# A change to a kernel

A Trainium2 kernel in raw Bass. Each change is traced through the code before it is run; then its result is given, and at the end why.

## The inputs

From the reference program:

~~~python
kernel_name = 'mk_xattn_ffn_d2_seqx_r4_0dbe17'
~~~

The reference program's inputs, by name, type and shape:

~~~text
x: float32 [8, 256, 512]
ctx_2048: float32 [8, 256, 512]
mask_SxS2_bc0: bool [256, 256]
mask_BxS2_bk0: bool [8, 256]
L0_xattn_Wq: float32 [512, 512]
L0_xattn_bq: float32 [512]
L0_xattn_Wk: float32 [128, 512]
L0_xattn_bk: float32 [128]
L0_xattn_Wv: float32 [128, 512]
L0_xattn_bv: float32 [128]
L0_xattn_Wo: float32 [512, 512]
L0_xattn_bo: float32 [512]
L0_ffn_w1: float32 [2048, 512]
L0_ffn_g1: float32 [512]
L0_ffn_w2: float32 [2048, 512]
L0_ffn_g2: float32 [512]
L0_ffn_w3: float32 [512, 2048]
L0_ffn_g3: float32 [2048]
L1_xattn_gamma: float32 []
L1_ffn_w_gate_up: float32 [4096, 512]
L1_ffn_w_down: float32 [512, 2048]
~~~

## The kernel

This version passes the check below. Parts that the changes do not touch are left out, as marked.

~~~python
from contextlib import ExitStack
from itertools import islice
import concourse.bass as bass
from concourse import mybir
ALU = mybir.AluOpType
ACT = mybir.ActivationFunctionType
AX = mybir.AxisListType
F32 = mybir.dt.float32
BF16 = mybir.dt.bfloat16
U8 = mybir.dt.uint8
P = 128
BATCH, SEQ, D = 8, 256, 512
TOKENS = BATCH * SEQ
DC = D // P
ST = SEQ // P
HEADS, GROUPS, HD = 32, 8, 16
SHARE = HEADS // GROUPS
KV = GROUPS * HD
FF = 2048
FC = FF // P
HEADS1 = 8
HD1 = SEQ // HEADS1
LN_EPS = 1e-5
RMS_EPS = 1e-8
ROUND = 12582912.0
MASKED = -1e30
DMA = 16
# ... lines 28 to 31 left out
def need(engine, semaphore, value):
    if isinstance(value, int) and value <= 0:
        return
    engine.wait_ge(semaphore, value)
def hold(engine, semaphore, value, engine_steps):
    need(engine, semaphore, value)
    if not isinstance(value, int):
        engine.sem_inc(engine_steps, 1)
class Chain:
    def __init__(self, engine, semaphore, base=0, steps=None):
        self.engine, self.semaphore, self.base, self.steps, self.count = engine, semaphore, base, steps, 0
    def link(self, instruction):
        self.count += 1
        instruction.then_inc(self.semaphore, 1)
        hold(self.engine, self.semaphore, self.base + self.count, self.steps)
# ... lines 47 to 50 left out
        sb = lambda name, shape, dt: ctx.enter_context(nc.sbuf_tensor(name, shape, dt))
# ... lines 52 to 58 left out
        cols, at = {}, 0
# ... lines 60 to 111 left out
def build_masked_attention(nc, io, keep, x_in, x_out):
    MU = 4 * GROUPS
# ... lines 114 to 119 left out
    with ExitStack() as ctx:
        sb = lambda name, shape, dt: ctx.enter_context(nc.sbuf_tensor(name, shape, dt))
        xz = sb("a_xz", [P, ST, D], F32)
        z = sb("a_z", [P, ST, D], F32)
        xr = sb("a_xr", [P, ST, D], F32)
        bn = sb("a_bn", [P, ST, 6], F32)
        mv = sb("a_mv", [P, ST, 2], F32)
# ... lines 127 to 154 left out
        sc = sb("a_scalars", [P, 24, 3], F32)
        X = ctx.enter_context(nc.psum_tensor("a_psX", [P, 4, 512], F32))
# ... lines 157 to 166 left out
        at = 0
# ... lines 168 to 179 left out
        def run(engine, project, inputs, maxima, attend, total):
# ... lines 181 to 185 left out
            def step(b, par, kind, ahead=2):
                if ahead == 2:
                    inputs(b + 2)
                attend(b, par, b + 1 if ahead else None, kind)
                project(b + 2 if ahead == 2 else None, par, b + 1 if ahead else None, b)
# ... lines 191 to 201 left out
        def max_units(e):
            at = lambda e: MU * (min(max(e, M0), M1) - M0) // (M1 - M0)
            return range(at(e), at(e + 1))
        @block.sync
        def _(sp):
# ... lines 207 to 213 left out
            def load(r, kind):
                hold(sp, s["tern_used"], 3 * r, s["steps"])
                column = (r if kind == "sum" else r - ROUNDS) * TU
                sp.dma_start(tern[:], io["w123"].rearrange("p (j n) -> p j n", j=3)[:, :, bass.ds(column, TU)])\
                    .then_inc(s["tern_loaded"], DMA)
# ... lines 219 to 283 left out
                g.tensor_tensor(rstd[:], ve[:], keep["half"][:, 0:ST], ALU.pow).then_inc(s["rstd_done"], 1)
# ... lines 285 to 295 left out
        def _(act):
# ... lines 297 to 323 left out
            def attend(b, par, n, kind):
                for e in range(EG):
                    for u in (2 * e, 2 * e + 1):
                        act.wait_ge(s["score_units"], EU * b + u + 1)
                        need(act, s["pv_done"], DC * b + e // 4 - 1)
                        act.activation(pr[:, e % 8, 2 * (u % 2):2 * (u % 2) + 2, :],
                                       B[:, u % 2, :].rearrange("p (h t) -> p h t", h=2), ACT.Exp,
                                       scale=HD ** -0.5).then_inc(s["exp_done"], 1)
                    for k, j in round_at(kind, e, "round"):
                        r = rounds(b, kind)[k]
                        act.wait_ge(s["tern_loaded"], (r + 1) * DMA)
                        act.activation(tern[:, j, :], tern[:, j, :], ACT.Tanh,
                                       scale=keep["inv_mean"][:, j:j + 1]).then_inc(s["tanh_done"], 1)
# ... lines 337 to 344 left out
        def _(dve):
# ... lines 346 to 408 left out
                        v.tensor_tensor(xr[:, t, :], X[:, 2 + t, :], xr[:, t, :], ALU.add).then_inc(s["x_updated"], 1)
# ... lines 410 to 461 left out
            def total():
                ch = Chain(dve, s["scalar_chain"])
# ... lines 464 to 469 left out
                v.tensor_scalar(sc[:, 6, :], mean, 0.25, None, ALU.is_ge).then_inc(s["ln_in"], 1)
                ch.link(v.tensor_tensor(sc[:, 7, :], mean, mean, ALU.mult))
                ch.link(v.tensor_scalar(sc[:, 8, :], sc[:, 7, :], 1.0 / 13, 1.0 / 11, ALU.mult, ALU.add))
                at = 8
# ... lines 474 to 484 left out
                ch.link(v.tensor_scalar(keep["level"][:], sc[:, 23, :], 1.0 / 127, None, ALU.mult))
            def project_and_read(n, par, m, b):
# ... lines 487 to 491 left out
                if isinstance(b, int) and b == 1:
                    dve.wait_ge(s["total_done"], 1)
                    v.tensor_scalar(sc[:, 0, :], TOT, 1.0 / (D * FF), None, ALU.mult).then_inc(s["total_read"], 1)
# ... lines 495 to 497 left out
        def _(pe):
            halves = (("w_hi", 0), ("w_hi", 1), ("w_lo", 0))
            def project(n, par, m, b):
                if n is not None:
# ... lines 502 to 504 left out
                    for t in range(ST):
                        for c in range(DC):
                            dst = X[:, 2 + c // 2, (c % 2) * SEQ + t * P:(c % 2) * SEQ + (t + 1) * P]
                            last = pe.transpose(dst, z[:, t, c * P:(c + 1) * P], keep["ident"][:])
                    last.then_inc(s["zt_done"], 1)
                if m is not None:
                    hold(pe, s["m_split"], 2 * (m + 1), s["steps"])
                    pe.transpose(X[:, 1, :].bitcast(BF16)[:, 0:P], m2[:].rearrange("p a n -> p (a n)"),
                                 keep["ident_bf"][:]).then_inc(s["mt_done"], 1)
# ... lines 514 to 555 left out
            def max_unit(n, par, u):
                grp, qt, pair = u // 4, (u // 2) % 2, u % 2
                if u == 0:
                    pe.wait_ge(s["stacked"], (n + 1) * 7 * DMA)
                    need(pe, s["x_updated"], ST * (n - 1))
                    if isinstance(n, int) and n < 2:
                        pe.wait_ge(s["init"], 10)
                if u >= 4:
                    pe.wait_ge(s["max_done"], MU * n + u - 3)
                for j in range(2):
# ... lines 566 to 568 left out
                    last = pe.matmul(X[:, u % 4, j * SEQ:(j + 1) * SEQ], qs[par][0:K_MAX, h, qt * P:(qt + 1) * P],
# ... lines 570 to 574 left out
            def scores(b, par, e):
                grp, kt = e // 2, e % 2
                for pair in range(2):
# ... lines 578 to 580 left out
                    pe.matmul(B[:, u % 2, :], keep["ident_bf"][:], keep["mask_k"][:, kt].rearrange("p a q -> p (a q)"),
# ... lines 582 to 599 left out
                    last.then_inc(s["pv_done"], 1)
            def attend(b, par, n, kind):
                pe.wait_ge(s["shift_loaded"], (b + 1) * DMA)
                scores(b, par, 0)
                for e in range(EG):
                    if e + 1 < EG:
                        scores(b, par, e + 1)
                    if n is not None:
                        for u in max_units(e):
                            max_unit(n, 1 - par, u)
                    weigh(b, par, e)
            run(pe, project, lambda n: None, maxima, attend, lambda: None)
# ... lines 612 to 902 stand in the diff
    EG = 2 * QT
    WU = 3 * DC * FF // BATCH
    WP = 3
    with ExitStack() as ctx:
        sb = lambda name, shape, dt: ctx.enter_context(nc.sbuf_tensor(name, shape, dt))
        xz = sb("c_xz", [P, ST, D], F32)
        z = sb("c_z", [P, ST, D], F32)
        xr = sb("c_xr", [P, ST, D], F32)
        z_hi = sb("c_z_hi", [P, ST, D], BF16)
        z_lo = sb("c_z_lo", [P, ST, D], BF16)
        cn = sb("c_ctx", [P, ST, D], F32)
        c_hi = sb("c_ctx_hi", [P, ST, D], BF16)
        c_lo = sb("c_ctx_lo", [P, ST, D], BF16)
        bn = sb("c_bn", [P, ST, 6], F32)
        mv = sb("c_mv", [P, ST, 2], F32)
# ... lines 918 to 930 left out
        A = ctx.enter_context(nc.psum_tensor("c_psA", [P, 2, 512], F32))
        B = ctx.enter_context(nc.psum_tensor("c_psB", [P, 2, 512], F32))
        O = ctx.enter_context(nc.psum_tensor("c_psO", [P, 2, 512], F32))
        S = ctx.enter_context(nc.psum_tensor("c_psS", [P, 2, 512], F32))
        names = ("xz_loaded ctx_loaded v_loaded xr_loaded gamma_loaded bn_done mv_done ve_done rstd_done z_ready z_hi z_lo "
                 "c_hi c_lo q_out k_out stacked0 stacked1 max_units max_done m_split mt_done mt_copied mt_out shift_loaded "
                 "score_units exp_done pv_done recip_done ret_done x_updated stored stage_loaded stage_hi stage_lo init steps").split()
        s = {n: ctx.enter_context(nc.semaphore("c_" + n)) for n in names}
        stacked = [s["stacked0"], s["stacked1"]]
        block = ctx.enter_context(nc.Block())
        K1 = 3 * HD1
        def run(engine, first, attend):
            first()
            attend(0, 0, 1, 2)
            attend(1, 1, 2, 3)
            with engine.Fori(0, (BATCH - 4) // 2) as i:
                attend(2 * i + 2, 0, 2 * i + 3, 2 * i + 4)
                attend(2 * i + 3, 1, 2 * i + 4, 2 * i + 5)
            attend(BATCH - 2, 0, BATCH - 1, None)
            attend(BATCH - 1, 1, None, None)
# ... lines 951 to 953 left out
        def _(sp):
            def loads(n):
                hold(sp, s["z_ready"], n * ST, s["steps"])
                sp.dma_start(xz[:], x_in[bass.ds(n * SEQ, SEQ), :].rearrange("(t p) d -> p t d", p=P))\
                    .then_inc(s["xz_loaded"], DMA)
# ... lines 959 to 991 left out
            def store(b):
                hold(sp, s["x_updated"], ST * (b + 1), s["steps"])
                sp.dma_start(x_out[bass.ds(b * SEQ, SEQ), :].rearrange("(t p) d -> p t d", p=P), xr[:])\
                    .then_inc(s["stored"], DMA)
# ... lines 996 to 1007 left out
            def attend(b, par, n, m):
# ... lines 1009 to 1014 left out
                sp.dma_start(stage[:], io["w_last"][:, bass.ds(b * WU, WU)]).then_inc(s["stage_loaded"], DMA)
# ... lines 1016 to 1023 left out
                sp.dma_start(xr[:], x_in[bass.ds(b * SEQ, SEQ), :].rearrange("(t p) d -> p t d", p=P))\
                    .then_inc(s["xr_loaded"], DMA)
# ... lines 1026 to 1030 left out
            sp.wait_ge(s["stored"], BATCH * DMA)
        @block.gpsimd
        def _(pool):
            g = nc.gpsimd
            def context(n):
                need(pool, s["k_out"], n * 2 * DMA)
                pool.wait_ge(s["c_hi"], n + 1)
                g.tensor_tensor(c_lo[:], cn[:], c_hi[:], ALU.subtract).then_inc(s["c_lo"], 1)
            def inputs(n):
                hold(pool, s["mv_done"], ST * (n + 1), s["steps"])
                g.tensor_scalar(ve[:], mv[:, :, 1], LN_EPS, None, ALU.add).then_inc(s["ve_done"], 1)
                pool.wait_ge(s["ve_done"], n + 1)
                g.tensor_tensor(rstd[:], ve[:], keep["half"][:, 0:ST], ALU.pow).then_inc(s["rstd_done"], 1)
            def low(n):
                need(pool, s["q_out"], n * 2 * DMA)
                pool.wait_ge(s["z_hi"], n + 1)
                g.tensor_tensor(z_lo[:], z[:], z_hi[:], ALU.subtract).then_inc(s["z_lo"], 1)
# ... lines 1048 to 1055 left out
            def update(b, quad):
                hold(pool, s["ret_done"], 2 * b + quad + 1, s["steps"])
                hold(pool, s["xr_loaded"], (b + 1) * DMA, s["steps"])
                g.tensor_tensor(xr[:, quad, :], ret[:], xr[:, quad, :], ALU.add).then_inc(s["x_updated"], 1)
# ... lines 1060 to 1127 left out
        def _(dve):
# ... lines 1129 to 1137 left out
            def scale(n):
# ... lines 1139 to 1200 left out
        def _(pe):
            def maximum(n, par, quad, u):
                at = MQ * (2 * n + quad)
# ... lines 1204 to 1267 left out
def build_gated_ffn(nc, io, keep, x_in, out):
    CT = 4
    NCH = TOKENS // (CT * P)
    with ExitStack() as ctx:
        sb = lambda name, shape, dt: ctx.enter_context(nc.sbuf_tensor(name, shape, dt))
        xz = sb("d_xz", [P, CT, D], F32)
        z = sb("d_z", [P, CT, D], F32)
        xr = sb("d_xr", [P, CT, D], F32)
        bn = sb("d_bn", [P, CT, 6], F32)
        mv = sb("d_mv", [P, CT, 2], F32)
# ... lines 1278 to 1280 left out
        silu = sb("d_silu", [P, 2, 512], F32)
# ... lines 1282 to 1284 left out
        DN = ctx.enter_context(nc.psum_tensor("d_psD", [P, CT, 512], F32))
# ... lines 1286 to 1293 left out
        def run(engine, prepare, transpose, step):
            prepare(0)
            transpose(0)
            step(0, True)
            with engine.Fori(1, NCH - 1) as c:
                step(c, True)
            step(NCH - 1, False)
        @block.sync
        def _(sp):
            def rows(dram, c):
                return dram[bass.ds(c * CT * P, CT * P), :].rearrange("(t p) d -> p t d", p=P)
            def prepare(c):
                hold(sp, s["z_ready"], CT * c, s["steps"])
                sp.dma_start(xz[:], rows(x_in, c)).then_inc(s["xz_loaded"], DMA)
            def step(c, ahead):
                if ahead:
                    prepare(c + 1)
                hold(sp, s["stored"], c * DMA, s["steps"])
                sp.dma_start(xr[:], rows(x_in, c)).then_inc(s["xr_loaded"], DMA)
                hold(sp, s["x_updated"], CT * (c + 1), s["steps"])
                sp.dma_start(rows(out, c), xr[:]).then_inc(s["stored"], DMA)
# ... lines 1315 to 1317 left out
        def _(pool):
            g = nc.gpsimd
            def prepare(c):
                hold(pool, s["mv_done"], CT * (c + 1), s["steps"])
                g.tensor_scalar(ve[:], mv[:, :, 1], LN_EPS, None, ALU.add).then_inc(s["ve_done"], 1)
                pool.wait_ge(s["ve_done"], c + 1)
                g.tensor_tensor(rstd[:], ve[:], keep["half"][:, 0:CT], ALU.pow).then_inc(s["rstd_done"], 1)
# ... lines 1325 to 1327 left out
            def transpose(c):
                for k in range(DC):
                    act.wait_ge(s["zt_done"], DC * c + k + 1)
                    act.activation(zt[0][:, k, :], GU[:, k, :], ACT.Copy).then_inc(s["zt_hi"], 1)
            def step(c, ahead):
                def high(i):
                    act.wait_ge(s["h_done"], FC * c + i + 1)
                    if i == 0:
                        need(act, s["d_done"], CT * c)
                    act.activation(ht[0][:, i, :], h[:, i % 2, :], ACT.Copy).then_inc(s["h_hi"], 1)
                for i in range(FC):
                    act.wait_ge(s["g_done"], FC * c + i + 1)
                    need(act, s["h_done"], FC * c + i - 1)
                    act.activation(silu[:, i % 2, :], GU[:, i % 2, :], ACT.Silu).then_inc(s["silu_done"], 1)
                    if i >= 1:
                        high(i - 1)
                high(FC - 1)
                if ahead:
                    transpose(c + 1)
# ... lines 1347 to 1350 left out
            def prepare(c):
                dve.wait_ge(s["xz_loaded"], (c + 1) * DMA)
                need(dve, s["rstd_done"], c)
                for t in range(CT):
                    v.bn_stats(bn[:, t, :], xz[:, t, :]).then_inc(s["bn_done"], 1)
                for t in range(CT):
                    hold(dve, s["bn_done"], CT * c + t + 1, s["steps"])
                    v.bn_aggr(mv[:, t, :], bn[:, t, :]).then_inc(s["mv_done"], 1)
                dve.wait_ge(s["rstd_done"], c + 1)
                need(dve, s["zt_done"], DC * c)
                dve.wait_ge(s["mv_done"], CT * (c + 1))
                for t in range(CT):
                    v.tensor_scalar(z[:, t, :], xz[:, t, :], mv[:, t, 0:1], rstd[:, t:t + 1],
                                    ALU.subtract, ALU.mult).then_inc(s["z_ready"], 1)
            def transpose(c):
                for k in range(DC):
                    dve.wait_ge(s["zt_hi"], DC * c + k + 1)
                    v.tensor_tensor(zt[1][:, k, :], GU[:, k, :], zt[0][:, k, :], ALU.subtract).then_inc(s["zt_lo"], 1)
# ... lines 1369 to 1388 left out
                    v.tensor_tensor(xr[:, t, :], DN[:, t, :], xr[:, t, :], ALU.add).then_inc(s["x_updated"], 1)
# ... lines 1390 to 1392 left out
            def transpose(c):
                pe.wait_ge(s["z_ready"], CT * (c + 1))
                need(pe, s["silu_done"], FC * c)
                need(pe, s["h_done"], FC * c)
                for k in range(DC):
                    for t in range(CT):
                        last = pe.transpose(GU[:, k, t * P:(t + 1) * P], z[:, t, k * P:(k + 1) * P], keep["ident"][:])
                    last.then_inc(s["zt_done"], 1)
# ... lines 1401 to 1425 left out
        sb = lambda name, shape, dt: ctx.enter_context(nc.sbuf_tensor(name, shape, dt))
        keep = {
            "ident": sb("ident", [P, P], F32), "ident_bf": sb("ident_bf", [P, P], BF16),
            "ones": sb("ones", [P, P], F32), "half": sb("minus_half", [P, 4], F32),
            "round": sb("round_bias", [P, 1], F32),
            "inv_mean": sb("inv_mean", [P, 3], F32), "level": sb("level", [P, 3], F32),
        }
# ... lines 1433 to 1490 left out
~~~

## The check

Each version is built for the chip and then run in the instruction-level simulator with its race detector on. The run must end, and the outputs must be finite and agree with the reference within bounds. A version can fail by a data race, a semaphore race, a deadlock, NaN or inf, wrong values, a read of memory that it has not written, or a refusal by the build. The simulator fills memory that was never written with NaN and refuses most reads of bytes that still belong to an earlier tile.

## Change 1, to the kernel above

~~~diff
--- before.py
+++ after.py
@@ -612,291 +612,343 @@
 def build_ternary_ffn(nc, io, keep, x_in, x_out):
     NT = TOKENS // P
     NF = FF // 512
+    RING, RU = 10, 4
+    CHUNKS = [("x", 0, 0), ("x", 0, 1)]
+    for t in range(NT + 2):
+        CHUNKS += [("h", t - 2, i) for i in range(NF) if t >= 2]
+        CHUNKS += [("x", t + 1, j) for j in range(2) if t + 1 < NT]
+    AT = {c: k for k, c in enumerate(CHUNKS)}
+    TAKEN = {c: (c[2] % 2, sum(1 for d in CHUNKS[:k + 1] if d[2] % 2 == c[2] % 2)) for k, c in enumerate(CHUNKS)}
     with ExitStack() as ctx:
         sb = lambda name, shape, dt: ctx.enter_context(nc.sbuf_tensor(name, shape, dt))
-        xz = sb("b_xz", [P, D], F32)
-        xr = sb("b_xr", [P, D], F32)
+        xt = sb("b_x", [P, RING, D], F32)
         g12 = sb("b_g12", [P, 2, D], F32)
         g3 = sb("b_g3", [P, FF], F32)
-        bn = sb("b_bn", [P, 6], F32)
-        mv = sb("b_mv", [P, 2], F32)
-        u = sb("b_u", [P, 2, D], F32)
-        um = sb("b_u_rounded", [P, 2, D], F32)
-        xq = sb("b_xq", [P, 2, D], BF16)
-        xqt = sb("b_xq_t", [P, 2, DC, P], BF16)
-        amax = sb("b_amax", [P, 2], F32)
-        sc = sb("b_scalars", [P, 8], F32)
-        sc2 = sb("b_scalars2", [P, 2, 2], F32)
-        kx = sb("b_kx", [P, 2], F32)
-        dqx = sb("b_dqx", [P, 2], F32)
-        dqx_now = sb("b_dqx_now", [P, 2], F32)
+        bn = sb("b_bn", [P, RU, 6], F32)
+        mv = sb("b_mv", [P, RU, 2], F32)
+        u = sb("b_u", [P, RU, 2, D], F32)
+        amax = sb("b_amax", [P, RU, 2], F32)
+        cx = sb("b_chain_x", [P, 8, 2], F32)
+        cx2 = sb("b_chain_x2", [P, 3, 2, 2], F32)
+        kx = sb("b_kx", [P, RU, 2], F32)
+        dqx = sb("b_dqx", [P, RU, 2], F32)
+        um = sb("b_u_rounded", [P, 2, 2, D], F32)
+        xqt = sb("b_xq_t", [P, 2, 2, DC * P], BF16)
         silu = sb("b_silu", [P, 2, 512], F32)
         h = sb("b_h", [P, NF, 512], F32)
-        sq = sb("b_sq", [P, 2, 512], F32)
-        ssq = sb("b_ssq", [P, NF], F32)
-        u3 = sb("b_u3", [P, NF, 512], F32)
-        am3 = sb("b_am3", [P, NF], F32)
-        red = sb("b_red", [P, 2], F32)
-        sc3 = sb("b_scalars3", [P, 8], F32)
-        k3 = sb("b_k3", [P, 1], F32)
-        dq3 = sb("b_dq3", [P, 1], F32)
-        dq3_now = sb("b_dq3_now", [P, 1], F32)
-        hm = sb("b_h_rounded", [P, FF], F32)
-        hq = sb("b_hq", [P, FF], BF16)
-        hqt = sb("b_hq_t", [P, FC, P], BF16)
-        minus = sb("b_minus_one", [P, 2], F32)
+        sq = sb("b_sq", [P, 2, 512], BF16)
+        ssq = sb("b_ssq", [P, 2, NF], F32)
+        u3 = sb("b_u3", [P, 2, NF, 512], F32)
+        am3 = sb("b_am3", [P, 2, 2], F32)
+        red = sb("b_red", [P, 2, 2], F32)
+        ch = sb("b_chain_h", [P, 4], F32)
+        k3 = sb("b_k3", [P, 2], F32)
+        dq3 = sb("b_dq3", [P, 4], F32)
+        hm = sb("b_h_rounded", [P, 2, FF], F32)
+        hqt = sb("b_hq_t", [P, 2, FC * P], BF16)
+        minus = sb("b_minus_one", [P, 4], F32)
+        unround = sb("b_minus_round", [P, 1], F32)
         G = ctx.enter_context(nc.psum_tensor("b_psG", [P, 2, 512], F32))
         V = ctx.enter_context(nc.psum_tensor("b_psV", [P, 2, 512], F32))
-        TX = ctx.enter_context(nc.psum_tensor("b_psTX", [P, 2, DC, P], BF16))
-        TH = ctx.enter_context(nc.psum_tensor("b_psTH", [P, 2, FC // 2, P], BF16))
+        T = ctx.enter_context(nc.psum_tensor("b_psT", [P, 3, 512], F32))
         DN = ctx.enter_context(nc.psum_tensor("b_psD", [P, 512], F32))
-        names = ("g_loaded xz_loaded xr_loaded bn_done mv_done u_done amax_done pool_x kx_done dqx_done xq_rounded xq_done tx_done "
-                 "xqt_done g_done v_done silu_done h_done ssq_done u3_done am3_done red_done pool_h h_scaled "
-                 "h_rounded hq_done th_done hqt_act hqt_dve d_done x_updated stored dqx_taken dq3_taken init steps").split()
+        names = ("g_loaded x_loaded0 x_loaded1 x_loaded2 x_loaded3 bn_done mv_done u_done amax_done pool_x kx_done um_done filled taken_act taken_dve g_done "
+                 "v_done silu_done h_done ssq_done u3_done am3_done red_done pool_h k3_done hm_done d_done x_updated "
+                 "stored init").split()
         s = {n: ctx.enter_context(nc.semaphore("b_" + n)) for n in names}
+        loaded = [s[f"x_loaded{i}"] for i in range(4)]
+        taken = [s["taken_act"], s["taken_dve"]]
         block = ctx.enter_context(nc.Block())
         w = keep["w123t"]
         w12 = [w[:, j].rearrange("p (k n) -> p k n", k=DC) for j in range(2)]
         w3 = w[:, 2].rearrange("p (i n) -> p i n", i=FC)
-        def run(engine, prepare, quantise, step):
-            prepare(0)
-            quantise(0)
-            prepare(1)
-            step(0, False, 2)
-            with engine.Fori(1, NT - 2) as t:
-                step(t, True, 2)
-            step(NT - 2, True, 1)
-            step(NT - 1, True, 0)
-            step(NT, True, -1)
+        NX, NH = 13, 4
         @block.sync
         def _(sp):
+            def load(t):
+                need(sp, loaded[t % 4], t // 4 * DMA)
+                sp.dma_start(xt[:, t % RING, :], x_in[t * P:(t + 1) * P, :]).then_inc(loaded[t % 4], DMA)
+            load(0)
+            load(1)
             for j in range(2):
                 sp.dma_start(g12[:, j, :], io[f"g{j + 1}"].partition_broadcast(P)).then_inc(s["g_loaded"], DMA)
+            load(2)
+            load(3)
             sp.dma_start(g3[:], io["g3"].partition_broadcast(P)).then_inc(s["g_loaded"], DMA)
-            def prepare(t):
-                hold(sp, s["u_done"], 2 * t, s["steps"])
-                sp.dma_start(xz[:], x_in[bass.ds(t * P, P), :]).then_inc(s["xz_loaded"], DMA)
-            def step(t, before, ahead):
-                if before:
-                    hold(sp, s["x_updated"], t, s["steps"])
-                    sp.dma_start(x_out[bass.ds((t - 1) * P, P), :], xr[:]).then_inc(s["stored"], DMA)
-                    if ahead >= 0:
-                        hold(sp, s["stored"], t * DMA, s["steps"])
-                if ahead >= 0:
-                    sp.dma_start(xr[:], x_in[bass.ds(t * P, P), :]).then_inc(s["xr_loaded"], DMA)
-                if ahead >= 2:
-                    prepare(t + 2)
-            def order(t, before, ahead):
-                if ahead >= 2:
-                    prepare(t + 2)
-                step(t, before, min(ahead, 1))
-            run(sp, prepare, lambda t: None, order)
+            for t in range(4, RING):
+                load(t)
+            for t in range(NT):
+                sp.wait_ge(s["x_updated"], t + 1)
+                sp.dma_start(x_out[t * P:(t + 1) * P, :], xt[:, t % RING, :]).then_inc(s["stored"], DMA)
+                if t + RING < NT:
+                    sp.wait_ge(s["stored"], (t + 1) * DMA)
+                    load(t + RING)
             sp.wait_ge(s["stored"], NT * DMA)
         @block.gpsimd
         def _(pool):
             g = nc.gpsimd
+            def x_chain(p):
+                at = NX * (p // 2)
+                own = slice(p % RU, p % RU + 2)
+                var = mv[:, own, 1]
+                def link(k, instruction):
+                    instruction.then_inc(s["pool_x"], 1)
+                    pool.wait_ge(s["pool_x"], at + k)
+                pool.wait_ge(s["mv_done"], p + 2)
+                link(1, g.tensor_scalar(cx[:, 0, :], var, LN_EPS, None, ALU.add))
+                link(2, g.tensor_tensor(cx[:, 1, :], cx[:, 0, :], keep["half"][:, 0:2], ALU.pow))
+                link(3, g.tensor_tensor(cx[:, 2, :], cx[:, 1, :], cx[:, 1, :], ALU.mult))
+                yield
+                link(4, g.tensor_tensor(cx[:, 3, :], cx[:, 2, :], var, ALU.mult))
+                link(5, g.tensor_scalar(cx[:, 4, :], cx[:, 3, :], RMS_EPS, None, ALU.add))
+                link(6, g.tensor_tensor(cx[:, 5, :], cx[:, 4, :], keep["half"][:, 0:2], ALU.pow))
+                link(7, g.tensor_tensor(cx[:, 6, :], cx[:, 5, :], cx[:, 1, :], ALU.mult))
+                yield
+                link(8, g.tensor_scalar(cx[:, 7, :], cx[:, 6, :], 127.0, None, ALU.mult))
+                pool.wait_ge(s["amax_done"], p + 2)
+                spread = [cx[:, k, :].rearrange("p (t o) -> p t o", o=1).broadcast_to([P, 2, 2]) for k in (6, 7)]
+                link(9, g.tensor_tensor(cx2[:, 0], amax[:, own, :], spread[0], ALU.mult))
+                link(10, g.tensor_scalar(cx2[:, 1], cx2[:, 0], 1e-4, None, ALU.max))
+                yield
+                link(11, g.tensor_tensor(cx2[:, 2], cx2[:, 1], minus[:].rearrange("p (t j) -> p t j", j=2), ALU.pow))
+                if p >= RU:
+                    pool.wait_ge(s["um_done"], 2 * (p - RU + 2))
+                    pool.wait_ge(s["h_done"], NF * (p - RU + 2))
+                link(12, g.tensor_tensor(kx[:, own, :], cx2[:, 2], spread[1], ALU.mult))
+                link(13, g.tensor_tensor(dqx[:, own, :], cx2[:, 1], keep["level"][:, 0:2].rearrange("p (o j) -> p o j", o=1)
+                                         .broadcast_to([P, 2, 2]), ALU.mult))
+                pool.sem_inc(s["kx_done"], 2)
+                yield
+            def h_chain(t):
+                at = NH * t
+                def link(k, instruction):
+                    instruction.then_inc(s["pool_h"], 1)
+                    pool.wait_ge(s["pool_h"], at + k)
+                pool.wait_ge(s["red_done"], 2 * (t + 1))
+                link(1, g.tensor_scalar(ch[:, 0:1], red[:, t % 2, 0:1], 1.0 / FF, RMS_EPS, ALU.mult, ALU.add))
+                link(2, g.tensor_tensor(ch[:, 1:2], ch[:, 0:1], keep["half"][:, 0:1], ALU.pow))
+                link(3, g.tensor_scalar(ch[:, 2:3], red[:, t % 2, 1:2], ch[:, 1:2], 1e-4, ALU.mult, ALU.max))
+                link(4, g.tensor_tensor(ch[:, 3:4], ch[:, 2:3], minus[:, 0:1], ALU.pow))
+                if t >= 2:
+                    pool.wait_ge(s["hm_done"], t - 1)
+                g.tensor_scalar(k3[:, t % 2:t % 2 + 1], ch[:, 3:4], ch[:, 1:2], 127.0, ALU.mult, ALU.mult)\
+                    .then_inc(s["k3_done"], 1)
+                if t >= 4:
+                    pool.wait_ge(s["x_updated"], t - 3)
+                g.tensor_tensor(dq3[:, t % 4:t % 4 + 1], ch[:, 2:3], keep["level"][:, 2:3], ALU.mult).then_inc(s["k3_done"], 1)
+                pool.wait_ge(s["k3_done"], 2 * (t + 1))
+            def gated(t, n):
+                pool.wait_ge(s["h_done"], NF * t + n + 1)
+                if t >= 2:
+                    pool.wait_ge(s["hm_done"], t - 1)
+                g.tensor_tensor(u3[:, t % 2, n, :], h[:, n, :], g3[:, n * 512:(n + 1) * 512], ALU.mult)\
+                    .then_inc(s["u3_done"], 1)
             g.memset(minus[:], -1.0).then_inc(s["init"], 1)
-            pool.wait_ge(s["init"], 1)
-            def prepare(t):
-                hold(pool, s["mv_done"], t + 1, s["steps"])
-                N = 9
-                ch = Chain(pool, s["pool_x"], N * t, s["steps"])
-                ch.link(g.tensor_scalar(sc[:, 0:1], mv[:, 1:2], LN_EPS, None, ALU.add))
-                ch.link(g.tensor_tensor(sc[:, 1:2], sc[:, 0:1], keep["half"][:, 0:1], ALU.pow))
-                ch.link(g.tensor_tensor(sc[:, 2:3], sc[:, 1:2], sc[:, 1:2], ALU.mult))
-                ch.link(g.tensor_tensor(sc[:, 3:4], sc[:, 2:3], mv[:, 1:2], ALU.mult))
-                ch.link(g.tensor_scalar(sc[:, 4:5], sc[:, 3:4], RMS_EPS, None, ALU.add))
-                ch.link(g.tensor_tensor(sc[:, 5:6], sc[:, 4:5], keep["half"][:, 0:1], ALU.pow))
-                ch.link(g.tensor_tensor(sc[:, 6:7], sc[:, 5:6], sc[:, 1:2], ALU.mult))
-                hold(pool, s["amax_done"], 2 * (t + 1), s["steps"])
-                ch.link(g.tensor_scalar(sc2[:, 0, :], amax[:], sc[:, 6:7], 1e-4, ALU.mult, ALU.max))
-                ch.link(g.tensor_tensor(sc2[:, 1, :], sc2[:, 0, :], minus[:], ALU.pow))
-                assert ch.count == N
-                hold(pool, s["xq_rounded"], 2 * t, s["steps"])
-                g.tensor_scalar(kx[:], sc2[:, 1, :], sc[:, 6:7], 127.0, ALU.mult, ALU.mult).then_inc(s["kx_done"], 1)
-                hold(pool, s["dqx_taken"], t, s["steps"])
-                g.tensor_tensor(dqx[:], sc2[:, 0, :], keep["level"][:, 0:2], ALU.mult).then_inc(s["dqx_done"], 1)
-            def step(t, before, ahead):
-                if ahead < 0:
-                    return
-                for n in range(NF):
-                    if n == 0:
-                        need(pool, s["h_rounded"], t)
-                    hold(pool, s["h_done"], NF * t + n + 1, s["steps"])
-                    g.tensor_tensor(u3[:, n, :], h[:, n, :], g3[:, n * 512:(n + 1) * 512], ALU.mult)\
-                        .then_inc(s["u3_done"], 1)
-                hold(pool, s["red_done"], 2 * (t + 1), s["steps"])
-                N = 4
-                ch = Chain(pool, s["pool_h"], N * t, s["steps"])
-                ch.link(g.tensor_scalar(sc3[:, 0:1], red[:, 0:1], 1.0 / FF, RMS_EPS, ALU.mult, ALU.add))
-                ch.link(g.tensor_tensor(sc3[:, 1:2], sc3[:, 0:1], keep["half"][:, 0:1], ALU.pow))
-                ch.link(g.tensor_scalar(sc3[:, 2:3], red[:, 1:2], sc3[:, 1:2], 1e-4, ALU.mult, ALU.max))
-                ch.link(g.tensor_tensor(sc3[:, 3:4], sc3[:, 2:3], minus[:, 0:1], ALU.pow))
-                assert ch.count == N
-                hold(pool, s["dq3_taken"], t, s["steps"])
-                g.tensor_scalar(k3[:], sc3[:, 3:4], sc3[:, 1:2], 127.0, ALU.mult, ALU.mult).then_inc(s["h_scaled"], 1)
-                g.tensor_tensor(dq3[:], sc3[:, 2:3], keep["level"][:, 2:3], ALU.mult).then_inc(s["h_scaled"], 1)
-                if ahead >= 2:
-                    prepare(t + 2)
+            g.memset(unround[:], -ROUND).then_inc(s["init"], 1)
+            pool.wait_ge(s["init"], 2)
+            for _part in x_chain(0):
+                pass
             pool.wait_ge(s["g_loaded"], 3 * DMA)
-            run(pool, prepare, lambda t: None, step)
+            for t in range(NT + 1):
+                chain = iter(())
+                if t % 2 == 0 and t + 2 < NT:
+                    chain = x_chain(t + 2)
+                if t >= 1:
+                    h_chain(t - 1)
+                if t < NT:
+                    for n in range(NF):
+                        gated(t, n)
+                        next(chain, None)
         @block.scalar
         def _(act):
-            def quantise(t):
-                act.wait_ge(s["tx_done"], t + 1)
-                act.activation(xqt[:], TX[:], ACT.Copy).then_inc(s["xqt_done"], 1)
-            def step(t, before, ahead):
-                def squares(n):
-                    act.wait_ge(s["h_done"], NF * t + n + 1)
-                    need(act, s["red_done"], 2 * t)
-                    need(act, s["ssq_done"], NF * t + n - 1)
-                    act.activation(sq[:, n % 2, :], h[:, n, :], ACT.Square, accum_out=ssq[:, n:n + 1]).then_inc(s["ssq_done"], 1)
-                if before:
-                    act.wait_ge(s["h_scaled"], 2 * t)
-                    act.wait_ge(s["am3_done"], NF * t)
-                    need(act, s["hq_done"], t - 1)
-                    act.activation(hm[:], u3[:].rearrange("p n d -> p (n d)"), ACT.Identity, scale=k3[:],
-                                   bias=keep["round"][:]).then_inc(s["h_rounded"], 1)
-                if ahead >= 0:
-                    act.wait_ge(s["dqx_taken"], t + 1)
-                    for n in range(NF):
-                        act.wait_ge(s["g_done"], NF * t + n + 1)
-                        need(act, s["h_done"], NF * t + n - 1)
-                        act.activation(silu[:, n % 2, :], G[:, n % 2, :], ACT.Silu, scale=dqx_now[:, 0:1])\
-                            .then_inc(s["silu_done"], 1)
-                        if n >= 1:
-                            squares(n - 1)
-                    squares(NF - 1)
-                if before:
-                    act.wait_ge(s["th_done"], t)
-                    act.activation(hqt[:, 0:FC // 2], TH[:, 0], ACT.Copy).then_inc(s["hqt_act"], 1)
-                if ahead >= 1:
-                    quantise(t + 1)
-            run(act, lambda t: None, quantise, step)
+            def rounded(t):
+                act.wait_ge(s["kx_done"], 2 * (t // 2 + 1))
+                act.wait_ge(s["u_done"], t + 1)
+                if t >= 2:
+                    act.wait_ge(s["filled"], AT["x", t - 2, 1] + 1)
+                for j in range(2):
+                    act.activation(um[:, t % 2, j, :], u[:, t % RU, j, :], ACT.Identity, scale=kx[:, t % RU, j:j + 1],
+                                   bias=keep["round"][:]).then_inc(s["um_done"], 1)
+            def take(kind, t, i):
+                if (kind, t, i) not in AT:
+                    return
+                act.wait_ge(s["filled"], AT[kind, t, i] + 1)
+                dst = xqt[:, t % 2, i, :] if kind == "x" else hqt[:, t % 2, i * 512:(i + 1) * 512]
+                act.activation(dst, T[:, AT[kind, t, i] % 3, :], ACT.Identity, bias=unround[:]).then_inc(s["taken_act"], 1)
+            def gate(t, n):
+                act.wait_ge(s["g_done"], NF * t + n + 1)
+                need(act, s["h_done"], NF * t + n - 1)
+                act.activation(silu[:, n % 2, :], G[:, n % 2, :], ACT.Silu, scale=dqx[:, t % RU, 0:1])\
+                    .then_inc(s["silu_done"], 1)
+            def squares(t, n):
+                act.wait_ge(s["h_done"], NF * t + n + 1)
+                if t >= 2:
+                    act.wait_ge(s["red_done"], 2 * (t - 1))
+                need(act, s["ssq_done"], NF * t + n - 1)
+                act.activation(sq[:, n % 2, :], h[:, n, :], ACT.Square, accum_out=ssq[:, t % 2, n:n + 1])\
+                    .then_inc(s["ssq_done"], 1)
+            def scaled(t):
+                act.wait_ge(s["k3_done"], 2 * (t + 1))
+                act.wait_ge(s["u3_done"], NF * (t + 1))
+                if t >= 2:
+                    act.wait_ge(s["filled"], AT["h", t - 2, NF - 1] + 1)
+                act.activation(hm[:, t % 2, :], u3[:, t % 2].rearrange("p n d -> p (n d)"), ACT.Identity,
+                               scale=k3[:, t % 2:t % 2 + 1], bias=keep["round"][:]).then_inc(s["hm_done"], 1)
+            act.wait_ge(s["init"], 2)
+            rounded(0)
+            take("x", 0, 0)
+            for t in range(NT + 2):
+                now = t < NT
+                if now:
+                    gate(t, 0)
+                take("h", t - 2, 0)
+                if now:
+                    squares(t, 0)
+                if t + 1 < NT:
+                    rounded(t + 1)
+                if now:
+                    gate(t, 1)
+                    squares(t, 1)
+                    gate(t, 2)
+                take("h", t - 2, 2)
+                if now:
+                    squares(t, 2)
+                    gate(t, 3)
+                if 1 <= t <= NT:
+                    scaled(t - 1)
+                if now:
+                    squares(t, 3)
+                take("x", t + 1, 0)
         @block.vector
         def _(dve):
             v = nc.vector
             def prepare(t):
-                dve.wait_ge(s["xz_loaded"], (t + 1) * DMA)
-                hold(dve, s["kx_done"], t, s["steps"])
-                v.bn_stats(bn[:], xz[:]).then_inc(s["bn_done"], 1)
-                hold(dve, s["bn_done"], t + 1, s["steps"])
-                v.bn_aggr(mv[:], bn[:]).then_inc(s["mv_done"], 1)
+                r = t % RU
+                dve.wait_ge(loaded[t % 4], (t // 4 + 1) * DMA)
+                if t >= RU:
+                    dve.wait_ge(s["kx_done"], 2 * ((t - RU) // 2 + 1))
+                    dve.wait_ge(s["um_done"], 2 * (t - RU + 1))
+                v.bn_stats(bn[:, r, :], xt[:, t % RING, :]).then_inc(s["bn_done"], 1)
+                dve.wait_ge(s["bn_done"], t + 1)
+                v.bn_aggr(mv[:, r, :], bn[:, r, :]).then_inc(s["mv_done"], 1)
                 dve.wait_ge(s["mv_done"], t + 1)
-                for j in range(2):
-                    v.scalar_tensor_tensor(out=u[:, j, :], in0=xz[:], scalar=mv[:, 0:1], in1=g12[:, j, :],
-                                           op0=ALU.subtract, op1=ALU.mult).then_inc(s["u_done"], 1)
-                for j in range(2):
-                    dve.wait_ge(s["u_done"], 2 * t + j + 1)
-                    v.tensor_reduce(amax[:, j:j + 1], u[:, j, :], AX.X, ALU.max, apply_absolute_value=True)\
-                        .then_inc(s["amax_done"], 1)
-            def quantise(t):
-                dve.wait_ge(s["kx_done"], t + 1)
-                for j in range(2):
-                    v.tensor_scalar(um[:, j, :], u[:, j, :], kx[:, j:j + 1], ROUND, ALU.mult, ALU.add)\
-                        .then_inc(s["xq_rounded"], 1)
-                need(dve, s["tx_done"], t)
-                for j in range(2):
-                    dve.wait_ge(s["xq_rounded"], 2 * t + j + 1)
-                    v.tensor_scalar(xq[:, j, :], um[:, j, :], ROUND, 127.0, ALU.subtract, ALU.min)\
-                        .then_inc(s["xq_done"], 1)
-            def step(t, before, ahead):
-                if ahead >= 0:
-                    dve.wait_ge(s["dqx_done"], t + 1)
-                    need(dve, s["silu_done"], NF * t)
-                    v.tensor_copy(dqx_now[:], dqx[:]).then_inc(s["dqx_taken"], 1)
-                    dve.wait_ge(s["dqx_taken"], t + 1)
-                def gate(n):
-                    dve.wait_ge(s["v_done"], NF * t + n + 1)
-                    dve.wait_ge(s["silu_done"], NF * t + n + 1)
-                    need(dve, s["u3_done"], NF * (t - 1) + n + 1)
-                    need(dve, s["ssq_done"], NF * (t - 1) + n + 1)
-                    v.scalar_tensor_tensor(out=h[:, n, :], in0=V[:, n % 2, :], scalar=dqx_now[:, 1:2],
-                                           in1=silu[:, n % 2, :], op0=ALU.mult, op1=ALU.mult).then_inc(s["h_done"], 1)
-                def largest(n):
-                    dve.wait_ge(s["u3_done"], NF * t + n + 1)
-                    v.tensor_reduce(am3[:, n:n + 1], u3[:, n, :], AX.X, ALU.max, apply_absolute_value=True)\
-                        .then_inc(s["am3_done"], 1)
-                if ahead >= 0:
-                    gate(0)
-                if before:
-                    dve.wait_ge(s["h_scaled"], 2 * t)
-                    need(dve, s["x_updated"], t - 1)
-                    v.tensor_copy(dq3_now[:], dq3[:]).then_inc(s["dq3_taken"], 1)
-                    dve.wait_ge(s["h_rounded"], t)
-                    need(dve, s["th_done"], t - 1)
-                    v.tensor_scalar(hq[:], hm[:], ROUND, 127.0, ALU.subtract, ALU.min).then_inc(s["hq_done"], 1)
-                if ahead >= 0:
-                    gate(1)
-                if ahead >= 1:
-                    quantise(t + 1)
-                if ahead >= 0:
-                    largest(0)
-                    gate(2)
-                    largest(1)
-                    gate(3)
-                    largest(2)
-                    largest(3)
-                    dve.wait_ge(s["ssq_done"], NF * (t + 1))
-                    dve.wait_ge(s["am3_done"], NF * (t + 1))
-                    need(dve, s["h_scaled"], 2 * t)
-                    v.tensor_reduce(red[:, 0:1], ssq[:], AX.X, ALU.add).then_inc(s["red_done"], 1)
-                    v.tensor_reduce(red[:, 1:2], am3[:], AX.X, ALU.max).then_inc(s["red_done"], 1)
-                if before:
-                    dve.wait_ge(s["th_done"], t)
-                    v.tensor_copy(hqt[:, FC // 2:], TH[:, 1]).then_inc(s["hqt_dve"], 1)
-                if ahead >= 2:
-                    prepare(t + 2)
-                if before:
-                    dve.wait_ge(s["d_done"], t)
-                    dve.wait_ge(s["xr_loaded"], t * DMA)
-                    dve.wait_ge(s["dq3_taken"], t)
-                    v.scalar_tensor_tensor(out=xr[:], in0=DN[:], scalar=dq3_now[:], in1=xr[:], op0=ALU.mult,
-                                           op1=ALU.add).then_inc(s["x_updated"], 1)
-            dve.wait_ge(s["g_loaded"], 3 * DMA)
-            run(dve, prepare, quantise, step)
+                if t == 0:
+                    dve.wait_ge(s["g_loaded"], 3 * DMA)
+                v.scalar_tensor_tensor(out=u[:, r], in0=xt[:, t % RING, :].rearrange("p (o d) -> p o d", o=1)
+                                       .broadcast_to([P, 2, D]), scalar=mv[:, r, 0:1], in1=g12[:],
+                                       op0=ALU.subtract, op1=ALU.mult).then_inc(s["u_done"], 1)
+                dve.wait_ge(s["u_done"], t + 1)
+                v.tensor_reduce(amax[:, r, :], u[:, r], AX.X, ALU.max, apply_absolute_value=True)\
+                    .then_inc(s["amax_done"], 1)
+            def take(kind, t, i):
+                if (kind, t, i) not in AT:
+                    return
+                dve.wait_ge(s["filled"], AT[kind, t, i] + 1)
+                dst = xqt[:, t % 2, i, :] if kind == "x" else hqt[:, t % 2, i * 512:(i + 1) * 512]
+                v.tensor_scalar(dst, T[:, AT[kind, t, i] % 3, :], ROUND, 127.0, ALU.subtract, ALU.min)\
+                    .then_inc(s["taken_dve"], 1)
+            def gate(t, n):
+                dve.wait_ge(s["v_done"], NF * t + n + 1)
+                dve.wait_ge(s["silu_done"], NF * t + n + 1)
+                if t:
+                    dve.wait_ge(s["u3_done"], NF * (t - 1) + n + 1)
+                    dve.wait_ge(s["ssq_done"], NF * (t - 1) + n + 1)
+                v.scalar_tensor_tensor(out=h[:, n, :], in0=V[:, n % 2, :], scalar=dqx[:, t % RU, 1:2],
+                                       in1=silu[:, n % 2, :], op0=ALU.mult, op1=ALU.mult).then_inc(s["h_done"], 1)
+            def largest(t, half):
+                dve.wait_ge(s["u3_done"], NF * t + 2 * half + 2)
+                if t >= 2:
+                    dve.wait_ge(s["red_done"], 2 * (t - 1))
+                v.tensor_reduce(am3[:, t % 2, half:half + 1], u3[:, t % 2, 2 * half:2 * half + 2].rearrange("p n d -> p (n d)"),
+                                AX.X, ALU.max, apply_absolute_value=True).then_inc(s["am3_done"], 1)
+            def reduced(t):
+                dve.wait_ge(s["ssq_done"], NF * (t + 1))
+                dve.wait_ge(s["am3_done"], 2 * (t + 1))
+                if t >= 2:
+                    dve.wait_ge(s["k3_done"], 2 * (t - 1))
+                v.tensor_reduce(red[:, t % 2, 0:1], ssq[:, t % 2, :], AX.X, ALU.add).then_inc(s["red_done"], 1)
+                v.tensor_reduce(red[:, t % 2, 1:2], am3[:, t % 2, :], AX.X, ALU.max).then_inc(s["red_done"], 1)
+            def update(t):
+                dve.wait_ge(s["d_done"], t + 1)
+                dve.wait_ge(s["k3_done"], 2 * (t + 1))
+                v.scalar_tensor_tensor(out=xt[:, t % RING, :], in0=DN[:], scalar=dq3[:, t % 4:t % 4 + 1],
+                                       in1=xt[:, t % RING, :], op0=ALU.mult, op1=ALU.add).then_inc(s["x_updated"], 1)
+            prepare(0)
+            prepare(1)
+            take("x", 0, 1)
+            prepare(2)
+            prepare(3)
+            for t in range(NT + 3):
+                now = t < NT
+                if now:
+                    gate(t, 0)
+                if 1 <= t <= NT:
+                    largest(t - 1, 1)
+                    reduced(t - 1)
+                if t >= 3:
+                    update(t - 3)
+                if t + 4 < NT:
+                    prepare(t + 4)
+                if now:
+                    gate(t, 1)
+                take("h", t - 2, 1)
+                if now:
+                    gate(t, 2)
+                    largest(t, 0)
+                    gate(t, 3)
+                take("h", t - 2, 3)
+                take("x", t + 1, 1)
         @block.tensor
         def _(pe):
-            def quantise(t):
-                pe.wait_ge(s["xq_done"], 2 * (t + 1))
-                need(pe, s["xqt_done"], t)
+            def transposed(kind, t, i):
+                if (kind, t, i) not in AT:
+                    return
+                k = AT[kind, t, i]
+                if k >= 3:
+                    engine, count = TAKEN[CHUNKS[k - 3]]
+                    pe.wait_ge(taken[engine], count)
+                if kind == "x":
+                    pe.wait_ge(s["um_done"], 2 * t + i + 1)
+                    src = um[:, t % 2, i, :]
+                else:
+                    pe.wait_ge(s["hm_done"], t + 1)
+                    src = hm[:, t % 2, i * 512:(i + 1) * 512]
+                for c in range(DC):
+                    last = pe.transpose(T[:, k % 3, c * P:(c + 1) * P], src[:, c * P:(c + 1) * P], keep["ident"][:])
+                last.then_inc(s["filled"], 1)
+            def product(t, n, j, out, freed, done):
+                engine, count = TAKEN["x", t, j]
+                if n == 0:
+                    pe.wait_ge(taken[engine], count)
+                need(pe, s[freed], NF * t + n - 1)
+                for k in range(DC):
+                    last = pe.matmul(out[:, n % 2, :], xqt[:, t % 2, j, k * P:(k + 1) * P],
+                                     w12[j][:, k, n * 512:(n + 1) * 512], start=(k == 0), stop=(k == DC - 1))
+                last.then_inc(s[done], 1)
+            def down(t, i):
+                if ("h", t, i) not in AT:
+                    return
+                engine, count = TAKEN["h", t, i]
+                pe.wait_ge(taken[engine], count)
+                if i == 0:
+                    need(pe, s["x_updated"], t)
+                for k in range(4 * i, 4 * i + 4):
+                    last = pe.matmul(DN[:], hqt[:, t % 2, k * P:(k + 1) * P], w3[:, k, :], start=(k == 0), stop=(k == FC - 1))
+                if i == NF - 1:
+                    last.then_inc(s["d_done"], 1)
+            for j in range(2):
+                transposed("x", 0, j)
+            for t in range(NT + 2):
+                for n in range(NF):
+                    if t < NT:
+                        product(t, n, 0, G, "silu_done", "g_done")
+                        product(t, n, 1, V, "h_done", "v_done")
+                    if n:
+                        down(t - 2, n - 1)
+                    transposed("h", t - 2, n)
                 for j in range(2):
-                    for c in range(DC):
-                        last = pe.transpose(TX[:, j, c, :], xq[:, j, c * P:(c + 1) * P], keep["ident_bf"][:])
-                last.then_inc(s["tx_done"], 1)
-            def step(t, before, ahead):
-                if ahead >= 0:
-                    pe.wait_ge(s["xqt_done"], t + 1)
-                    for n in range(NF):
-                        need(pe, s["silu_done"], NF * t + n - 1)
-                        for k in range(DC):
-                            last = pe.matmul(G[:, n % 2, :], xqt[:, 0, k, :], w12[0][:, k, n * 512:(n + 1) * 512],
-                                             start=(k == 0), stop=(k == DC - 1))
-                        last.then_inc(s["g_done"], 1)
-                        need(pe, s["h_done"], NF * t + n - 1)
-                        for k in range(DC):
-                            last = pe.matmul(V[:, n % 2, :], xqt[:, 1, k, :], w12[1][:, k, n * 512:(n + 1) * 512],
-                                             start=(k == 0), stop=(k == DC - 1))
-                        last.then_inc(s["v_done"], 1)
-                if before:
-                    pe.wait_ge(s["hq_done"], t)
-                    need(pe, s["hqt_act"], t - 1)
-                    need(pe, s["hqt_dve"], t - 1)
-                    for i in range(FC):
-                        last = pe.transpose(TH[:, i // (FC // 2), i % (FC // 2), :], hq[:, i * P:(i + 1) * P],
-                                            keep["ident_bf"][:])
-                    last.then_inc(s["th_done"], 1)
-                if ahead >= 1:
-                    quantise(t + 1)
-                if before:
-                    pe.wait_ge(s["hqt_act"], t)
-                    need(pe, s["x_updated"], t - 1)
-                    for i in range(FC):
-                        if i == FC // 2:
-                            pe.wait_ge(s["hqt_dve"], t)
-                        last = pe.matmul(DN[:], hqt[:, i, :], w3[:, i, :], start=(i == 0), stop=(i == FC - 1))
-                    last.then_inc(s["d_done"], 1)
-            run(pe, lambda t: None, quantise, step)
+                    transposed("x", t + 1, j)
+                down(t - 2, NF - 1)
 def build_sequence_attention(nc, io, keep, x_in, x_out):
     QT = D // P
     MQ = 4 * QT
~~~

### Trace

1. The diff, hunk by hunk.
- Chunk tables `CHUNKS`, `AT`, `TAKEN` replace the shape of `run`; every loop becomes a Python loop.
- SBUF: `xt` with 10 slots replaces `xz`/`xr`; `u`, `mv`, `kx`, `dqx` get 4 slots; `um`, `xqt`, `u3`, `hm`, `hqt`, `ssq`, `am3`, `red`, `k3` get 2; `dq3` gets 4; `sq` becomes BF16; `unround` is new.
- PSUM: `T` `[P, 3, 512]` F32 replaces `TX` and `TH`.
- Semaphores: `x_loaded0..3`, `um_done`, `filled`, `taken_act`, `taken_dve`, `k3_done`, `hm_done`; `steps` goes.
- SP: ring loads and stores. Pool: `x_chain` per pair of tiles, `h_chain`, `gated`. ACT: `rounded`, `take`, `gate`, `squares`, `scaled`. DVE: `prepare`, `take`, `gate`, `largest`, `reduced`, `update`. PE: `transposed`, `product`, `down`.

2. Space. PSUM holds G 2 + V 2 + T 3 + DN 1 = 8 banks. The large SBUF tensors come to 20480+4096+8192+16384+8192+4096+4096+8192+2048+16384+16384+8192 = 116736 bytes. `w123t` adds 3·8192·2 = 49152, taking it to be BF16 like the `xqt` it multiplies, for about 166 KB. The rest of `keep` is partly unseen, but the margin to 208 KiB is large.

3. Do the chunk orders agree? NT = 16. `CHUNKS` is x00, x01, x10, x11, x20, x21, h00..h03, x30, x31, and so on. PE issues x0j, then in trip t h(t-2, 0..3) and x(t+1, 0..1); names outside `AT` return. ACT takes x00, then h(t-2,0), h(t-2,2), x(t+1,0). DVE takes x01, then h(t-2,1), h(t-2,3), x(t+1,1). These are the even and odd subsequences, so every `TAKEN` count is exact. The last are h(15,·) at trip 17, within both `range(NT + 2)` and `range(NT + 3)`.

4. T bank reuse: chunk k writes bank k%3 after `pe.wait_ge(taken[engine], count)` for chunk k-3, and readers wait for `filled` k+1. No bank has two engines at once. G waits on `silu_done` 4t+n-1, V on `h_done` 4t+n-1, DN on `x_updated` t.

5. Loads: can two DMAs fill one count? `load(t)` first waits for `t // 4 * DMA` on its own semaphore, so one is in flight on each. `g_loaded` is only waited at 48, before `g12` and `g3` are read. `load(t + RING)` follows `stored` (t+1)·16; stores 6..15 meet only the wait for 256, the full sum.

6. The generator has four yields, and each trip calls `next` four times. `pool.sem_inc(s["kx_done"], 2)` precedes the fourth yield, so it runs. It also follows a wait for link 13, so it signals completed writes. Even p from 0 to 14 gives 8·13 = 104 increments, matching `NX * (p // 2)`.

7. Four-slot reuse. For p=4, links 12 and 13 wait for `um_done` 4 and `h_done` 8: tiles 0 and 1 are rounded and gated. ACT's Silu reads of `dqx` are covered because the DVE gate waits for `silu_done`. `prepare(4)` waits for `kx_done` 2 and `um_done` 2, freeing `mv`, `amax` (read by Pool) and `u` slot 0 (read by ACT). Inside `prepare`, each dependent DVE instruction has its own wait.

8. Two-slot reuse.
- `um`: `rounded(t)` waits until x(t-2,1) is filled.
- `xqt`: the `filled` count of x(t,j) comes after `product(t-1)` on PE. The Trainium skill's TensorE page states that matmuls complete in program order, so reads by `product(t-2)` are over. `hqt` is the same with `down(t-2)`.
- `hm`: h(t-2,3) filled. `u3`: `hm_done` t-1, which itself follows k3, red and am3, hence DVE's reads.
- `red`: `k3_done` 2(t-1). `ssq`: `red_done` 2(t-1). `k3`: `hm_done` t-1.
- `dq3`, four slots: `x_updated` t-3 means update(t-4) is done.
- `h`: both `u3_done` and `ssq_done` of the previous tile.

9. Can trip t deadlock? Take t=5.
- DVE gate(5,0) needs PE product(5,0) and ACT gate(5,0); then largest(4,1), after gated(4,3); then reduced(4), after squares(4,3) from ACT trip 4; then update(2), after down(2,3) from PE trip 4. prepare(9) needs `um_done` 12, rounded(5), from ACT trip 4.
- Pool h_chain(4) needs `red_done` 10, available after DVE's gate(5,0). gated(5,n) needs `hm_done` 4, scaled(3), from ACT trip 4.
- PE h(3,0) needs `hm_done` 4. down(3,0) needs the ACT take and `x_updated` 3, update(2). down(3,1) needs DVE's take after gate(5,1), which waits only for `filled`.
- ACT scaled(4) needs h_chain(4), already free. rounded(6) needs `kx_done` 8, from chain p=6 in Pool trip 4. That chain's `mv_done` 8 comes from prepare(7) in DVE trip 3.

No cycle appears.

10. The first trip: x_chain(0) needs prepare(0) and (1), which DVE does before take(x01). PE x11 is chunk 3 and needs `taken_act` 1. DVE's largest(0,0) needs gated(0,1), behind part 1 of chain 2, which needs `mv_done` 4 from prepare(3) before the loop.

11. The tail: Pool trip 16 runs only h_chain(15); ACT trip 16 runs scaled(15) after the takes of h14, which need only PE. PE trip 17: down(15,0) needs update(14), in DVE trip 17 before its takes. DVE trip 18 runs update(15) on `d_done` 16. SP needs ring slots only up to tile 15, freed by update(5); prepare(15) in DVE trip 11 follows update(8).

12. Numerics. `um` = q + 12582912, an exact fp32 value, transposed as F32 into F32 PSUM. Identity with bias -ROUND gives q exactly, and |q| ≤ 127 fits BF16. Is the missing `min 127` on ACT a fault? The scale is 127 / max, so a rounded value cannot reach 127.5. The fused multiply-add on ACT differs only near ties. `kx` and `dqx` reproduce the old products; `spread` varies by tile and `level` by matrix, as they should.

13. Operands. `unround` and `minus` are guarded by `init` 2 on ACT and Pool. `sq` in BF16 is scratch only; the skill's activation-table page says the accumulator output sums fp32 results, and `ssq` is F32. The broadcast views have two free dims with a zero step, inputs only. Pool touches no PSUM. `amax` reduces `[P, 2, D]` to `[P, 2]`.

14. No fault was found. The riskiest access is Pool's rewrite of `dqx` while ACT and DVE read other slots; `pool.wait_ge(s["h_done"], NF * (p - RU + 2))` closes it. What remains is a builder's objection to a view or to BF16 `sq` beside `accum_out`. The forecast is that the version passes.

Verdict before the run: it passes the check (chance of passing: 85 in 100).

### Result

The version passed the check.

## Why change 1 passed

A near version failed with a semaphore race:

~~~text
SemaphoreRace: DVE (I-7731) waits for semaphore $164 b_x_loaded >= 16, which can be met by SP (I-6343) (incremented it to 16) and also by SP (I-6348) (incremented it to 64): on hardware the wait may pass after either.
~~~

From that version to this one:

~~~diff
--- before.py
+++ after.py
@@ -653,8 +653,9 @@
         T = ctx.enter_context(nc.psum_tensor("b_psT", [P, 3, 512], F32))
         DN = ctx.enter_context(nc.psum_tensor("b_psD", [P, 512], F32))
-        names = ("g_loaded x_loaded bn_done mv_done u_done amax_done pool_x kx_done um_done filled taken_act taken_dve g_done "
+        names = ("g_loaded x_loaded0 x_loaded1 x_loaded2 x_loaded3 bn_done mv_done u_done amax_done pool_x kx_done um_done filled taken_act taken_dve g_done "
                  "v_done silu_done h_done ssq_done u3_done am3_done red_done pool_h k3_done hm_done d_done x_updated "
                  "stored init").split()
         s = {n: ctx.enter_context(nc.semaphore("b_" + n)) for n in names}
+        loaded = [s[f"x_loaded{i}"] for i in range(4)]
         taken = [s["taken_act"], s["taken_dve"]]
         block = ctx.enter_context(nc.Block())
@@ -666,5 +667,6 @@
         def _(sp):
             def load(t):
-                sp.dma_start(xt[:, t % RING, :], x_in[t * P:(t + 1) * P, :]).then_inc(s["x_loaded"], DMA)
+                need(sp, loaded[t % 4], t // 4 * DMA)
+                sp.dma_start(xt[:, t % RING, :], x_in[t * P:(t + 1) * P, :]).then_inc(loaded[t % 4], DMA)
             load(0)
             load(1)
@@ -823,5 +825,5 @@
             def prepare(t):
                 r = t % RU
-                dve.wait_ge(s["x_loaded"], (t + 1) * DMA)
+                dve.wait_ge(loaded[t % 4], (t // 4 + 1) * DMA)
                 if t >= RU:
                     dve.wait_ge(s["kx_done"], 2 * ((t - RU) // 2 + 1))
~~~

The weakest place is the input ring. SP issues `load(0)` to `load(3)` with no wait that holds one x load behind another, and a DMA adds its 16 in parts, as its engines finish. The DMA page of the Trainium skill states that two DMAs in flight on one semaphore can fill each other's count, and asks for one semaphore per in-flight slot.

The near version had all x loads on `x_loaded`, with DVE waiting for `(t + 1) * DMA`. Its message says that the wait for 16 can be met by the increment to 16 and also by the one to 64. These are likely `load(0)` and `load(3)`, since the message does not name tiles. `bn_stats` could then read a tile that has not fully landed.

Here `loaded[t % 4]` gives the first four loads a semaphore each. From `load(4)` on, `need(sp, loaded[t % 4], t // 4 * DMA)` holds a load until the previous one on that semaphore is complete. The wait in `prepare`, `(t // 4 + 1) * DMA`, therefore has one DMA that can meet it. `g_loaded` may stay shared because it is awaited only at its full sum, 48. `stored` is awaited after each of stores 0 to 5, and then only at 256. The deciding rule is that a wait for one DMA's count must not be one that another DMA in flight can fill: the skill page describes that hazard, and the message reports it.

The trace in hindsight. The forecast was right. Step 5 decided it: it asked whether two DMAs can fill one count and closed that with the `need` line and the full sums 48 and 256. Recounted: eight PSUM banks, 116736 bytes, chunk 3 as x11, `um_done` 12 for `prepare(9)`, `kx_done` 8 for `rounded(6)`, and 104 `pool_x` increments all hold. Step 2 rested partly on the left-out tensors of `keep`, and inferred that `w123t` is BF16. Step 14 named the `dqx` slots as riskiest, while the near run points at the loads of step 5. The pass settles in the build and simulator the doubts on the broadcast views and on BF16 `sq` beside `accum_out`. A chip run: not run.

To carry over. When a change lets several DMA loads be in flight ahead of their reader, check for each intermediate wait that every DMA it does not count raises that semaphore only after the wait, or after the DMAs it counts are complete. A shared count is safe when awaited at its full sum, or when each DMA that a wait does not count is held until that wait has passed or until the DMAs it counts are complete.
